# A change to a kernel

A Trainium2 kernel in raw Bass. Each change is traced through the code before it is run; then its result is given, and at the end why.

## The inputs

From the reference program:

~~~python
kernel_name = 'mk_gnn_resnorm_d2_gnn_r32_5ad580'
~~~

The reference program's inputs, by name, type and shape:

~~~text
x: float32 [3125, 64]
src: int32 [100000]
dst: int32 [100000]
edge_attr_16: float32 [100000, 16]
edge_type_4: int32 [100000]
L0_gnn_W1e: float32 [144, 64]
L0_gnn_b1e: float32 [64]
L0_gnn_W2e: float32 [64, 64]
L0_gnn_b2e: float32 [64]
L0_gnn_W1n: float32 [128, 64]
L0_gnn_b1n: float32 [64]
L0_gnn_W2n: float32 [64, 64]
L0_gnn_b2n: float32 [64]
L1_gnn_W0: float32 [4, 64, 64]
L1_gnn_root0: float32 [64, 64]
L1_gnn_b0: float32 [64]
L1_gnn_W1: float32 [4, 64, 64]
L1_gnn_root1: float32 [64, 64]
L1_gnn_b1: float32 [64]
L1_gnn_W2: float32 [4, 64, 64]
L1_gnn_root2: float32 [64, 64]
L1_gnn_b2: float32 [64]
~~~

## The kernel

This version passes the check below. Parts that the changes do not touch are left out, as marked.

~~~python
from contextlib import ExitStack
import concourse.bass as bass
from concourse import mybir
ALU = mybir.AluOpType
ACT = mybir.ActivationFunctionType
X_AXIS = mybir.AxisListType.X
F32 = mybir.dt.float32
BF16 = mybir.dt.bfloat16
I32 = mybir.dt.int32
U32 = mybir.dt.uint32
I16 = mybir.dt.int16
U16 = mybir.dt.uint16
P = 128
HID = 64
EPS = 1e-5
GT = 8
REC = HID + 4
ROW0, ROW1, PLACE, TYPE = HID, HID + 1, HID + 2, HID + 3
PER_BANK = 512 // REC
def gnn_kernel(nc, x, src, dst, edge_attr, edge_type, W1e, b1e, W2e, b2e, W1n, b1n, W2n, b2n,
               rel_w, rel_root, rel_b, out):
    N = x.shape[0]
    E, ED = edge_attr.shape
    R = rel_w[0].shape[0]
    NB = -(-N // P)
    NP = NB * P
    LAST = N - (NB - 1) * P
    EP = 125
    EC = E // EP
    EG = EC // GT
    TILES = (E + NB * (P - 1)) // P
    NG = -(-TILES // GT)
    QUADS = NG // 4
    GP = GT - 1
    LAST_TILES = TILES - (NG - 1) * GT
    BANKS = -(-NB // PER_BANK)
    CH = -(-NB // 4)
    LAYERS = 3
    assert EP * EC == E and EG % 2 == 0 and NG % 4 == 1 and GT * ED == P and R == 4
    recs = nc.dram_tensor("recs", [NG * GT * P, REC], F32, kind="Internal").ap()
    table0 = nc.dram_tensor("table0", [NP, HID], F32, kind="Internal").ap()
    table1 = nc.dram_tensor("table1", [NP * R, HID], F32, kind="Internal").ap()
    src_rows = nc.dram_tensor("src_rows", [NG, 2, P], I16, kind="Internal").ap()
    recs_by_group = recs.rearrange("(g p j) w -> p g (j w)", p=P, j=GT)
    tile_src = recs.rearrange("(g p j) w -> g p j w", p=P, j=GT)[:, :, :, ROW0:ROW0 + 1]
    def chunk(c):
        return range(4 * c, min(4 * c + 4, NB))
    with ExitStack() as ctx:
        def sb(name, shape, dt=F32):
            return ctx.enter_context(nc.sbuf_tensor(name, shape, dt))
        def ps(name, shape, dt=F32):
            return ctx.enter_context(nc.psum_tensor(name, shape, dt))
        def sem(name):
            return ctx.enter_context(nc.semaphore(name))
        ident = sb("ident", [P, P])
        ident_b = sb("ident_b", [P, P], BF16)
        ones = sb("ones", [P, P])
        before = sb("before", [P, P])
        iota_i = sb("iota_i", [P, P], I32)
# ... lines 60 to 76 left out
        b2n_c = sb("b2n_c", [HID, 1])
        w_rel = [sb(f"w_rel{l}", [HID, R + 1, HID]) for l in range(LAYERS)]
        b_rel = [sb(f"b_rel{l}", [P, HID]) for l in range(LAYERS)]
        xn = sb("xn", [P, NB, HID])
        x1 = sb("x1", [P, NB, HID])
        hn = sb("hn", [P, NB, HID])
        cat = sb("cat", [P, NP])
        dst_terms = sb("dst_terms", [P, BANKS, 512])
        terms_flat = dst_terms[:].rearrange("p a b -> p (a b)")
# ... lines 86 to 89 left out
        in_block = arena1[0:EP, 0:NB * EC // 2].bitcast(BF16).rearrange("p (k e) -> p k e", k=NB)
        y_rows = arena1[:, 0:NB * R * HID].rearrange("p (b w) -> p b w", b=NB)
        root = arena1[:, NB * R * HID:NB * (R + 1) * HID].rearrange("p (b w) -> p b w", b=NB)
        v = arena1[:, NB * (R + 1) * HID:NB * (R + 2) * HID].rearrange("p (b w) -> p b w", b=NB)
        weight = arena2[:, 0:NG * GT * R].rearrange("p (t r) -> p t r", r=R)
        def edge_row(k, dt=F32):
            return arena2[0:EP, k * EC:(k + 1) * EC].bitcast(dt)
# ... lines 97 to 137 left out
        def source_one_hot(l, s, m):
            if m == 0:
                return src_onehot[s]
            return src_onehot_early if l < LAYERS else src_onehot_late
        z = [sb(f"z{s}", [P, GT, HID]) for s in range(2)]
        src_cols = z[0][0:NG, 0:2 * P // HID, :].rearrange("g j f -> g (j f)").rearrange("g (m p) -> g m p", m=2)
# ... lines 144 to 151 left out
        sums_v = sums[:].rearrange("p (a b) -> p a b", a=BANKS)
        work = [ps(f"work{k}", [P, 512]) for k in range(4)]
        turned = work[0][:].bitcast(BF16)
        gathered_ps = [work[2 + s] for s in range(2)]
        def src_ps(l, s):
            return work[s if l > LAYERS else 1]
        def bank_blocks(c):
            return range(PER_BANK * c, min(PER_BANK * c + PER_BANK, NB))
        def bank_view(t, c, a, b):
            n = len(bank_blocks(c))
            return t[:, c, 0:n * REC].rearrange("p (i w) -> p i w", w=REC)[:, :, a:b]
# ... lines 163 to 173 left out
        dve_step = sem("dve_step")
        turn_mm = sem("turn_mm")
        turn_out = sem("turn_out")
        term_mm = sem("term_mm")
        src_terms_out = sem("src_terms_out")
        dst_terms_out = sem("dst_terms_out")
        table_stored = sem("table_stored")
        mean_ready = sem("mean_ready")
        mean_turned = sem("mean_turned")
        mean_t_out = sem("mean_t_out")
        agg_mm = sem("agg_mm")
        agg_out = sem("agg_out")
        hidden_mm = sem("hidden_mm")
        hidden_out = sem("hidden_out")
        delta_mm = sem("delta_mm")
        state_ready = sem("state_ready")
        back_mm = sem("back_mm")
        back_out = sem("back_out")
        var_ready = sem("var_ready")
        sd_ready = sem("sd_ready")
        normed = sem("normed")
        rel_mm = sem("rel_mm")
        y_out = sem("y_out")
        root_out = sem("root_out")
        layer_out = sem("layer_out")
        stored = sem("stored")
        counted = sem("counted")
        count_mm = sem("count_mm")
        off_ready = sem("off_ready")
        offsets_in = sem("offsets_in")
        ea_in = [sem(f"ea_in{s}") for s in range(2)]
        ea_turned = sem("ea_turned")
        ea_t_out = sem("ea_t_out")
        term_e_mm = sem("term_e_mm")
        rec_made = sem("rec_made")
        scatter_go = sem("scatter_go")
        rec_stored = [sem(f"rec_stored{s}") for s in range(2)]
        rec_loaded = [sem(f"rec_loaded{s}") for s in range(4)]
        rec_used = sem("rec_used")
        split_step = sem("split_step")
        split_ready = sem("split_ready")
        src_cols_in = sem("src_cols_in")
        src_rows_stored = sem("src_rows_stored")
        src_onehot_made = sem("src_onehot_made")
        src_gathered = sem("src_gathered")
# ... lines 219 to 233 left out
        def done(n, start=2):
            return n + 1 + start
        def reusable(n):
            return n + 1
        RECS = 4
        USES = [QUADS + 1, QUADS, QUADS, QUADS]
        def by_dma(l, u):
            return GP - 1 if (l < LAYERS and u == 3) or (l > LAYERS and u % 2) else GP
        def rows_of_four(l, s):
            return 16 * (by_dma(l, s) + by_dma(l, s + 2))
        def rows_of_layer(l, s):
            return rows_of_four(l, s) * QUADS + (16 * LAST_TILES if s == 0 else 0)
        def rows_landed(l, i, u, nt):
            before = sum(rows_of_layer(k, u % 2) for k in range(l)) + (16 * by_dma(l, u - 2) if u >= 2 else 0)
            return before + rows_of_four(l, u % 2) * i + 16 * min(nt, by_dma(l, u))
        def groups(eng, body):
            with eng.Fori(0, QUADS) as i:
                for u in range(4):
                    body(i, u, GP)
            body(QUADS, 0, LAST_TILES)
# ... lines 254 to 260 left out
                        body(i, u, GP)
                    ahead(i + (u + 1) // 4, (u + 1) % 4)
                    if not body_first:
                        body(i, u, GP)
            if before:
                before(QUADS, 0)
            body(QUADS, 0, LAST_TILES)
        block = ctx.enter_context(nc.Block())
        @block.sync
        def _(sp):
            for t, a in ((dst_i, dst), (src_i, src), (type_i, edge_type)):
                sp.dma_start(t, a.rearrange("(p e) -> p e", p=EP)).then_inc(edges_in, 16)
            sp.wait_ge(zeroed, 1)
            sp.dma_start(xn[:, 0:NB - 1, :],
                         x[0:(NB - 1) * P, :].rearrange("(b p) f -> p b f", p=P)).then_inc(x_in, 16)
            sp.dma_start(xn[0:LAST, NB - 1, :], x[(NB - 1) * P:N, :]).then_inc(x_in, 16)
            attr = edge_attr.rearrange("(p e) f -> p (e f)", p=EP)
            def load_attr(g, s):
                sp.wait_ge(ea_turned, g + 1)
                sp.dma_start(ea[s][:], attr[:, bass.ds(g * P, P)]).then_inc(ea_in[s], 16)
            def store_table0(l):
                sp.wait_ge(src_terms_out, CH * (l + 1))
                sp.dma_start(table0.rearrange("(b p) f -> p b f", p=P), hn[:]).then_inc(table_stored, 16)
            store_table0(0)
            sp.wait_ge(off_ready, 1)
            sp.dma_start(offsets[0:1, :], off_i[0:NG, :]).then_inc(offsets_in, 16)
            with sp.Fori(0, EG // 2) as i:
                for s in range(2):
                    load_attr(2 * i + s, s)
            for s in range(2):
                sp.wait_ge(rec_stored[s], 16 * GT * (EG // 2))
            for m in range(2):
                sp.dma_start(src_cols[:, m, :].unsqueeze(2), tile_src[:, :, GT - 1 - m, :],
                             allow_slow_non_contiguous=True).then_inc(src_cols_in, 16)
            sp.wait_ge(src_cols_cast, 1)
            sp.dma_start(src_rows, src_cols16).then_inc(src_rows_stored, 16)
            sp.wait_ge(src_rows_stored, 16)
            for l in range(2 * LAYERS):
                if 0 < l < LAYERS:
                    store_table0(l)
                if l >= LAYERS:
                    k = l - LAYERS
                    sp.wait_ge(y_out, NB * (k + 1))
                    sp.dma_start(table1.rearrange("(b p r) f -> p b (r f)", p=P, r=R),
                                 y_rows).then_inc(table_stored, 16)
                def load_group(i, u, nt, l=l):
                    g = 4 * i + u
                    sp.wait_ge(rec_used, done(l * NG + g - 4, RECS))
                    sp.dma_start(rec_in[u][:].rearrange("p j w -> p (j w)"),
                                 recs_by_group[:, bass.ds(g, 1), :].rearrange("p a w -> p (a w)")
                                 ).then_inc(rec_loaded[u], 16)
                    m = GT - by_dma(l, u)
                    sp.dma_start(src_in[u][:, 0:m, :], src_rows[bass.ds(g, 1), 0:m, :].to_broadcast([P, m, P])
                                 ).then_inc(rec_loaded[u], 16)
                groups(sp, load_group)
                if l == LAYERS:
                    sp.wait_ge(pair_zeroed, 1)
                    for k in range(1, LAYERS):
                        for m in range(2):
                            sp.dma_start(w_pair[m * HID:(m + 1) * HID, k - 1, 1 - m, :]
                                         .rearrange("i (r o) -> i r o", r=R),
                                         rel_w[k].rearrange("r i o -> i r o")).then_inc(pair_in, 16)
            sp.wait_ge(normed, 2)
            sp.dma_start(out[0:(NB - 1) * P, :].rearrange("(b p) f -> p b f", p=P),
                         hn[:, 0:NB - 1, :]).then_inc(stored, 16)
            sp.dma_start(out[(NB - 1) * P:N, :], hn[0:LAST, NB - 1, :]).then_inc(stored, 16)
            sp.wait_ge(stored, 32)
        @block.gpsimd
        def _(pool):
            pool.memset(ident[:], 0.0).then_inc(pool_step, 1)
            pool.memset(ones[:], 1.0).then_inc(pool_step, 1)
            pool.iota(iota_i[:], [[1, P]], base=0, channel_multiplier=0).then_inc(consts_made, 1)
            pool.iota(tile_i[:], [[1, GT]], base=0, channel_multiplier=GT).then_inc(consts_made, 1)
            pool.iota(node_i[:], [[P, NB]], base=0, channel_multiplier=1).then_inc(consts_made, 1)
            pool.wait_ge(pool_step, 2)
            pool.affine_select(out=ident[:], in_=ident[:], compare_op=ALU.not_equal, fill=1.0,
                               base=0, pattern=[[-1, P]], channel_multiplier=1).then_inc(consts_made, 1)
            pool.affine_select(out=before[:], in_=ones[:], compare_op=ALU.is_gt, fill=0.0,
                               base=0, pattern=[[1, P]], channel_multiplier=-1).then_inc(consts_made, 1)
            pool.wait_ge(recs_blank, 16)
            with pool.Fori(0, EG // 2) as i:
                for s in range(2):
                    pool.wait_ge(rec_made, 3 * (2 * i + s) + 9)
                    pool.sem_inc(scatter_go, 1)
                    for j in range(GT):
                        pool.indirect_dma_start(
                            recs, bass.IndirectOffsetOnAxis(ap=addr_out[s][:, j:j + 1].bitcast(U32), axis=0),
                            rec_out[s][:, j, :], None).then_inc(rec_stored[s], 16)
            for l in range(2 * LAYERS):
                pool.wait_ge(table_stored, 16 * (l + 1))
                table = table0 if l < LAYERS else table1
                field = ROW0 if l < LAYERS else ROW1
                def gather(i, u, nt, l=l):
                    n = l * NG + 4 * i + u
                    s = u % 2
                    pool.wait_ge(rec_used, done(n - 2, RECS))
                    pool.wait_ge(rec_loaded[u], 32 * (l * USES[u] + i + 1))
                    pool.sem_inc(gather_go, 1)
                    for j in range(min(nt, by_dma(l, u))):
                        pool.indirect_dma_start(
                            rows[s][:, j, :], None, table,
                            bass.IndirectOffsetOnAxis(ap=rec_in[u][:, j, field:field + 1].bitcast(U32), axis=0)
                        ).then_inc(rows_in[s], 16)
                groups(pool, gather)
        @block.scalar
        def _(act):
            act.wait_ge(zeroed, 1)
            for i in range(GT):
                act.dma_start(we8[ED * i:ED * (i + 1), i, :], W1e[2 * HID:2 * HID + ED, :]).then_inc(weights_in, 16)
            act.dma_start(w_ab[:, 0:HID], W1e[0:HID, :]).then_inc(weights_in, 16)
            act.dma_start(w_ab[:, HID:2 * HID], W1e[HID:2 * HID, :]).then_inc(weights_in, 16)
# ... lines 372 to 377 left out
            act.dma_start(b2n_c[:], b2n.rearrange("(f a) -> f a", a=1)).then_inc(weights_in, 16)
            act.dma_start(recs_by_group, no_edge[:].rearrange("p j w -> p (j w)").unsqueeze(1)
                          .to_broadcast([P, NG, GT * REC])).then_inc(recs_blank, 16)
            for l in range(LAYERS):
                act.dma_start(w_rel[l][:, 0:R, :], rel_w[l].rearrange("r i o -> i r o")).then_inc(rel_in, 16)
                act.dma_start(w_rel[l][:, R, :], rel_root[l]).then_inc(rel_in, 16)
                act.dma_start(b_rel[l][:], rel_b[l].partition_broadcast(P)).then_inc(rel_in, 16)
            def turn_state(t):
                for c in range(CH):
                    w = P * len(chunk(c))
                    act.wait_ge(turn_mm, CH * t + c + 1)
                    act.copy(cat[0:HID, 512 * c:512 * c + w], work[c % 2][0:HID, 0:w]).then_inc(turn_out, 1)
            def source_terms(l):
                for c in range(CH):
                    n = len(chunk(c))
                    act.wait_ge(term_mm, CH * l + c + 1)
                    act.copy(hn[:, 4 * c:4 * c + n, :],
                             work[c % 4][:, 0:P * n].rearrange("p (b w) -> p b w", b=n)[:, :, 0:HID]
                             ).then_inc(src_terms_out, 1)
            turn_state(0)
            source_terms(0)
            for q in (ea_t_out, onehot_out, onehot_t_out):
                act.sem_inc(q, 2)
            with act.Fori(0, EG // 2) as i:
                for s in range(2):
                    g = 2 * i + s
                    act.wait_ge(ea_turned, done(g))
                    act.wait_ge(term_e_mm, reusable(g))
                    act.copy(ea_t[s][:], work[s][:, 0:EP]).then_inc(ea_t_out, 1)
            for l in range(2 * LAYERS):
                if 0 < l < LAYERS:
                    source_terms(l)
                if l >= LAYERS:
# ... lines 411 to 416 left out
                    for b in range(NB):
                        act.wait_ge(rel_mm, NB * k + b + 1)
                        act.copy(y_rows[:, b, :], work[b % 4][:, 0:R * HID]).then_inc(y_out, 1)
                def one_hots(i, u, l=l):
                    n = l * NG + 4 * i + u
                    s = u % 2
                    if l <= LAYERS:
                        act.wait_ge(onehot_turned, done(n))
                        act.wait_ge(terms_gathered, reusable(n))
                        act.copy(onehot_t[s].rearrange("p j n -> p (j n)"), turned).then_inc(onehot_t_out, 1)
                    act.wait_ge(onehot_made, done(n))
                    act.wait_ge(summed, reusable(n))
                    act.copy(onehot[s][:], onehot_b[s][:]).then_inc(onehot_out, 1)
                def messages(i, u, nt, l=l):
                    n = l * NG + 4 * i + u
                    s = u % 2
                    if l >= LAYERS:
                        m = n - LAYERS * NG
                        act.wait_ge(src_turned, m + 1)
                        act.wait_ge(terms_gathered, reusable(n))
                        h = HID * (GT - by_dma(l, u))
                        act.copy(src_t[s][0:h, :], gathered_ps[s][0:h, HID:HID + P]).then_inc(src_t_out, 1)
                    if l < LAYERS:
                        act.wait_ge(z_ready, done(n))
                        act.activation(msg[s][:, :, 0:HID], z[s][:], ACT.Silu).then_inc(msg_ready, 1)
                staged_groups(act, one_hots, messages, body_first=l >= LAYERS)
                if l < LAYERS:
                    for c in range(CH):
                        w = P * len(chunk(c))
                        act.wait_ge(mean_turned, CH * l + c + 1)
                        act.copy(mean_t[:, 512 * c:512 * c + w], work[c % 2][0:HID + 1, 0:w]).then_inc(mean_t_out, 1)
                    for c in range(CH):
                        w = P * len(chunk(c))
                        act.wait_ge(agg_mm, CH * l + c + 1)
                        act.copy(cat[HID:P, 512 * c:512 * c + w], work[2 + c % 2][HID:P, 0:w]).then_inc(agg_out, 1)
                    for c in range(CH):
                        w = P * len(chunk(c))
                        act.wait_ge(hidden_mm, CH * l + c + 1)
                        act.activation(hidden[:, 512 * c:512 * c + w], work[c % 2][0:HID, 0:w], ACT.Silu,
                                       bias=b1n_c[:, 0:1]).then_inc(hidden_out, 1)
            act.wait_ge(var_ready, 2)
# ... lines 458 to 460 left out
        def _(pe):
# ... lines 462 to 464 left out
            def turn_state(t, nodes):
                for c in range(CH):
                    if c >= 2:
                        pe.wait_ge(turn_out, CH * t + c - 1)
                    for m, b in enumerate(chunk(c)):
                        ins = pe.transpose(work[c % 2][0:HID, m * P:(m + 1) * P], nodes[:, b, :], ident[:])
                    ins.then_inc(turn_mm, 1)
            def terms(l):
                for c in range(CH):
                    if c >= 4:
                        pe.wait_ge(src_terms_out, CH * l + c - 3)
                        pe.wait_ge(dst_terms_out, CH * l + c - 3)
                    for m, b in enumerate(chunk(c)):
                        ins = pe.matmul(work[c % 4][:, m * P:(m + 1) * P], cat[0:HID, b * P:(b + 1) * P],
                                        w_ab[:], start=True, stop=True)
                    ins.then_inc(term_mm, 1)
            turn_state(0, xn)
            pe.wait_ge(turn_out, CH)
            pe.wait_ge(counted, 1)
            pe.matmul(work[0][0:EP, 0:NB], before[0:EP, 0:EP], count[:], start=True, stop=True)
            pe.matmul(work[1][:, 0:NB], ones[0:EP, :], count[:], start=True, stop=True).then_inc(count_mm, 1)
            pe.wait_ge(dve_step, RANKED)
            pe.wait_ge(weights_in, 16 * (GT + 9))
            terms(0)
            pe.wait_ge(src_terms_out, CH)
            pe.wait_ge(dst_terms_out, CH)
            for q in (ea_turned, term_e_mm, onehot_turned, src_gathered, terms_gathered, summed):
                pe.sem_inc(q, 2)
            with pe.Fori(0, EG // 2) as i:
                for s in range(2):
                    g = 2 * i + s
                    pe.wait_ge(ea_in[s], 16 * (i + 1))
                    pe.wait_ge(ea_t_out, reusable(g))
                    pe.transpose(work[s][:, 0:EP], ea[s][:], ident[0:EP, 0:EP]).then_inc(ea_turned, 1)
                    pe.wait_ge(ea_t_out, done(g))
                    pe.wait_ge(rec_made, 3 * g + 1)
                    pe.matmul(work[2 + s][0:EP, :], ea_t[s][:], we8[:].rearrange("p i f -> p (i f)"),
                              start=True, stop=True).then_inc(term_e_mm, 1)
            pe.wait_ge(offsets_in, 16)
            pe.wait_ge(consts_cast, 1)
            pe.wait_ge(rec_made, 3 * EG + 6)
            for l in range(2 * LAYERS):
                if 0 < l < LAYERS:
                    pe.wait_ge(state_ready, CH * l)
                    terms(l)
                if l < LAYERS:
                    pe.wait_ge(src_terms_out, CH * (l + 1))
                    pe.wait_ge(dst_terms_out, CH * (l + 1))
                if l >= LAYERS:
                    k = l - LAYERS
                    if k == 0:
                        pe.wait_ge(rel_in, 16 * 3 * LAYERS)
                        pe.wait_ge(state_ready, CH * LAYERS)
                        for c in range(-(-NB // 8)):
                            if c >= 2:
                                pe.wait_ge(back_out, c - 1)
                            for m, b in enumerate(range(8 * c, min(8 * c + 8, NB))):
                                ins = pe.transpose(work[c % 2][:, m * HID:(m + 1) * HID],
                                                   cat[0:HID, b * P:(b + 1) * P], ident[0:HID, 0:HID])
                            ins.then_inc(back_mm, 1)
                        pe.wait_ge(normed, 1)
                    else:
                        pe.wait_ge(layer_out, k)
                        pe.wait_ge(pair_in, 16 * 2 * (LAYERS - 1))
                    turn_state(1 + k, x1 if k == 0 else hn)
                    pe.wait_ge(turn_out, CH * (2 + k))
                    for b in range(NB):
                        if b >= 4:
                            pe.wait_ge(y_out, NB * k + b - 3)
                            pe.wait_ge(root_out, NB * k + b - 3)
                        pe.matmul(work[b % 4][:, 0:(R + 1) * HID], cat[0:HID, b * P:(b + 1) * P],
                                  w_rel[k][:].rearrange("i r o -> i (r o)"), start=True, stop=True).then_inc(rel_mm, 1)
                    pe.wait_ge(y_out, NB * (k + 1))
                    pe.wait_ge(root_out, NB * (k + 1))
                pe.wait_ge(split_ready, l + 1)
                for a in range(BANKS):
                    pe.matmul(sums_v[:, a, :], zeros_b[:, 0:P], zeros_b[:], start=True, stop=True)
                def turn_one_hots(g, u, l=l):
                    n = l * NG + g
                    s = u % 2
                    if l > LAYERS:
                        return
                    pe.wait_ge(onehot_made, done(n))
                    pe.wait_ge(onehot_t_out, done(n - 1))
                    for j in range(GT):
                        ins = pe.transpose(turned[:, j * P:(j + 1) * P], onehot_b[s][:, j, :], ident_b[:])
                    ins.then_inc(onehot_turned, 1)
                def gather_sources(g, u, l=l):
                    n = l * NG + g
                    s = u % 2
                    pe.wait_ge(src_onehot_made, done(n))
                    pe.wait_ge(src_out, done(n - 1) if l <= LAYERS else reusable(n))
                    for m in range(GT - by_dma(l, u)):
                        source_nodes = source_one_hot(l, s, m)
                        for b in range(NB):
                            ins = pe.matmul(src_ps(l, s)[:, m * 3 * HID:(m + 1) * 3 * HID], source_nodes[:, b, :],
                                            src_split[:, b, :, :].rearrange("p k f -> p (k f)"),
                                            start=(b == 0), stop=(b == NB - 1))
                    ins.then_inc(src_gathered, 1)
                def tile_offsets(g):
                    loads[0] += 1
                    regs = [pe.alloc_register(f"off{loads[0]}_{j}") for j in range(GT)]
                    pe.load(regs, offsets[0:1, bass.ds(GT * g, GT)])
                    return regs, [pe.snap(r, min_val=0, max_val=512 * (BANKS - 1) + REC * (PER_BANK - 1))
                                  for r in regs]
                def gather_terms(g, u, l=l):
# ... lines 571 to 575 left out
                    if l <= LAYERS:
                        pe.wait_ge(onehot_t_out, done(n))
                        a, w = (0, HID) if l < LAYERS else (HID, R)
                        for j in range(GT):
                            ins = pe.matmul(gathered_ps[s][:, j * w:(j + 1) * w], onehot_t[s][:, j, :],
                                            terms_flat[:, bass.ds(off[j] + a, w)], start=True, stop=True)
                        for r in regs:
                            pe.free_register(r)
                    if l < LAYERS:
                        ins.then_inc(terms_gathered, 1)
                    else:
                        pe.wait_ge(src_out, done(n))
                        pe.transpose(gathered_ps[s][:, HID:HID + P], src_row[s][:], ident[:]).then_inc(src_turned, 1)
                def relate(g, u, l=l):
                    n = l * NG + g
                    s = u % 2
                    pe.wait_ge(src_t_out, n - LAYERS * NG + 1)
                    if by_dma(l, u) == GP:
                        pe.matmul(gathered_ps[s][:, R * HID:2 * R * HID], src_t[s][0:HID, :],
                                  w_rel[l - LAYERS][:, 0:R, :].rearrange("i r o -> i (r o)"),
                                  start=True, stop=True).then_inc(terms_gathered, 1)
                    else:
                        pe.matmul(gathered_ps[s][:], src_t[s][:],
                                  w_pair[:, l - LAYERS - 1, :, :].rearrange("i m w -> i (m w)"),
                                  start=True, stop=True).then_inc(terms_gathered, 1)
                def add_up(g, u, l=l):
                    n = l * NG + g
# ... lines 603 to 647 left out
                if l < LAYERS:
# ... lines 649 to 655 left out
                    for c in range(CH):
# ... lines 657 to 660 left out
                        pe.matmul(work[2 + c % 2][:, 0:w], w2e[:], mean_t[:, 512 * c:512 * c + w],
                                  start=True, stop=True).then_inc(agg_mm, 1)
                    for c in range(CH):
                        w = P * len(chunk(c))
# ... lines 665 to 667 left out
                        pe.matmul(work[c % 2][0:HID, 0:w], w1n[:], cat[:, 512 * c:512 * c + w],
                                  start=True, stop=True).then_inc(hidden_mm, 1)
                    for c in range(CH):
                        w = P * len(chunk(c))
# ... lines 672 to 674 left out
                        pe.matmul(work[2 + c % 2][0:HID, 0:w], w2n[:], hidden[:, 512 * c:512 * c + w],
                                  start=True, stop=True).then_inc(delta_mm, 1)
        @block.vector
        def _(dve):
            steps = [0]
            def step(ins):
                steps[0] += 1
                ins.then_inc(dve_step, 1)
                dve.wait_ge(dve_step, steps[0])
# ... lines 684 to 699 left out
            def destination_terms(l):
                for c in range(CH):
                    dve.wait_ge(src_terms_out, CH * l + c + 1)
                    for m, b in enumerate(chunk(c)):
                        at = REC * (b % PER_BANK)
                        ins = dve.tensor_copy(dst_terms[:, b // PER_BANK, at:at + HID],
                                              work[c % 4][:, m * P + HID:(m + 1) * P])
                    ins.then_inc(dst_terms_out, 1)
# ... lines 708 to 729 left out
            step(dve.tensor_tensor(passed[:], tile_f[:].unsqueeze(2).to_broadcast([P, GT, NB - 1]),
                                   tiles_end[:, 0:NB - 1].unsqueeze(1).to_broadcast([P, GT, NB - 1]), ALU.is_ge))
            step(dve.tensor_tensor(passed[:], passed[:],
                                   block_step[:].unsqueeze(1).to_broadcast([P, GT, NB - 1]), ALU.mult))
            step(dve.tensor_reduce(off_f[:], passed[:], X_AXIS, ALU.add))
            dve.tensor_copy(off_i[:], off_f[:]).then_inc(off_ready, 1)
            for k in range(NB):
                if k == NB // 2:
                    destination_terms(0)
                step(dve.tensor_tensor_scan(rank, ones_e[0:EP, :], in_block[:, k, :], first_slot[0:EP, k:k + 1],
                                            ALU.mult, ALU.add))
                step(dve.copy_predicated(slot_f, in_block[:, k, :].bitcast(U16), rank))
            step(dve.tensor_copy(slot_i, slot_f))
# ... lines 743 to 747 left out
            def make_records(g, i, s, first):
                dve.wait_ge(term_e_mm, done(g))
                if not first:
                    dve.wait_ge(rec_stored[s], 16 * GT * i)
                dve.tensor_tensor(rec_out[s][:, :, 0:HID],
                                  work[2 + s][0:EP, :].rearrange("p (j f) -> p j f", j=GT),
                                  b1e_all[0:EP, :].unsqueeze(1).to_broadcast([EP, GT, HID]),
                                  ALU.add).then_inc(rec_made, 1)
                dve.tensor_copy(rec_out[s][:, :, HID:REC].bitcast(I32),
                                meta_i[:, bass.ds(GT * g, GT), :]).then_inc(rec_made, 1)
                dve.tensor_copy(addr_out[s][:], addr[:, bass.ds(GT * g, GT)]).then_inc(rec_made, 1)
            dve.sem_inc(rec_made, 6)
            for s in range(2):
                make_records(s, 0, s, True)
            with dve.Fori(1, EG // 2) as i:
                for s in range(2):
# ... lines 764 to 769 left out
            dve.tensor_copy(src_cols16, src_cols.bitcast(I32)).then_inc(src_cols_cast, 1)
            def split(nodes):
                step(dve.tensor_copy(src_split[:, :, 0, :], nodes))
                step(dve.tensor_tensor(v, nodes, src_split[:, :, 0, :], ALU.subtract))
                step(dve.tensor_copy(src_split[:, :, 1, :], v))
                step(dve.tensor_tensor(v, v, src_split[:, :, 1, :], ALU.subtract))
                dve.tensor_copy(src_split[:, :, 2, :], v).then_inc(split_ready, 1)
            def norm(t, res):
                step(dve.tensor_reduce(stat[:, 0, :], v, X_AXIS, ALU.add))
                step(dve.tensor_scalar(stat[:, 0, :], stat[:, 0, :], 1.0 / HID, None, ALU.mult))
                step(dve.tensor_tensor(v, v, stat[:, 0, :].unsqueeze(2).to_broadcast([P, NB, HID]), ALU.subtract))
                step(dve.tensor_tensor(res[:], v, v, ALU.mult))
                dve.tensor_reduce(stat[:, 1, :], res[:], X_AXIS, ALU.add).then_inc(var_ready, 1)
                dve.wait_ge(sd_ready, t)
                step(dve.reciprocal(stat[:, 3, :], stat[:, 2, :]))
                dve.tensor_tensor(res[:], v, stat[:, 3, :].unsqueeze(2).to_broadcast([P, NB, HID]),
                                  ALU.mult).then_inc(normed, 1)
            for l in range(2 * LAYERS):
                if 0 < l < LAYERS:
                    destination_terms(l)
                if l >= LAYERS:
                    k = l - LAYERS
                    if k == 0:
                        for c in range(-(-NB // 8)):
                            n = min(8, NB - 8 * c)
                            dve.wait_ge(back_mm, c + 1)
                            dve.tensor_tensor(v[:, 8 * c:8 * c + n, :],
                                              work[c % 2][:, 0:n * HID].rearrange("p (b f) -> p b f", b=n),
                                              xn[:, 8 * c:8 * c + n, :], ALU.add).then_inc(back_out, 1)
                        dve.wait_ge(back_out, -(-NB // 8))
                        norm(1, x1)
                        dve.memset(w_pair, 0.0).then_inc(pair_zeroed, 1)
                        dve.wait_ge(rel_in, 16 * 3 * LAYERS)
                    for b in range(NB):
                        dve.wait_ge(y_out, NB * k + b + 1)
                        dve.tensor_tensor(root[:, b, :], work[b % 4][:, R * HID:(R + 1) * HID], b_rel[k][:],
                                          ALU.add).then_inc(root_out, 1)
                dve.wait_ge(src_terms_out, CH * min(l + 1, LAYERS))
                split(hn[:] if l != LAYERS else x1[:])
                def one_hots(i, u, l=l):
                    n = l * NG + 4 * i + u
                    s = u % 2
                    rec = rec_in[u]
                    dve.wait_ge(rec_loaded[u], 32 * (l * USES[u] + i + 1))
                    if l <= LAYERS:
                        dve.wait_ge(onehot_turned, reusable(n))
                    dve.wait_ge(onehot_out, reusable(n))
                    for j in range(GT):
                        ins = dve.tensor_scalar(onehot_b[s][:, j, :], iota_b[:], rec[:, j, PLACE:PLACE + 1], None,
                                                ALU.is_equal)
                    ins.then_inc(onehot_made, 1)
                    if l <= LAYERS:
                        source_one_hots(i, u)
                def source_one_hots(i, u, l=l):
                    n = l * NG + 4 * i + u
                    s = u % 2
                    dve.wait_ge(rec_loaded[u], 32 * (l * USES[u] + i + 1))
                    dve.wait_ge(src_gathered, reusable(n))
                    for m in range(GT - by_dma(l, u)):
                        ins = dve.tensor_tensor(source_one_hot(l, s, m),
                                                src_in[u][:, m:m + 1, :].to_broadcast([P, NB, P]), node_grid[:],
                                                ALU.is_equal)
                    ins.then_inc(src_onehot_made, 1)
                def source_sum(i, u, l=l):
                    m = GT - by_dma(l, u)
                    n = l * NG + 4 * i + u
                    s = u % 2
                    dve.wait_ge(src_gathered, done(n))
                    if l >= LAYERS:
                        dve.wait_ge(terms_gathered, reusable(n))
                    dve.tensor_reduce(src_row[s][:, 0:m * HID].rearrange("p (m f) -> p m f", m=m),
                                      src_ps(l, s)[:, 0:m * 3 * HID].rearrange("p (m k f) -> p m f k", m=m, k=3),
                                      X_AXIS, ALU.add).then_inc(src_out, 1)
                def messages(i, u, nt, l=l):
                    n = l * NG + 4 * i + u
                    s = u % 2
                    rec = rec_in[u]
                    types = rec[:, :, TYPE:TYPE + 1].to_broadcast([P, GT, R])
                    type_row = iota_r[:].unsqueeze(1).to_broadcast([P, GT, R])
                    dve.wait_ge(summed, reusable(n))
                    if l < LAYERS:
# ... lines 851 to 854 left out
                        nd = by_dma(l, u)
                        dve.tensor_tensor(z[s][:, 0:nd, :], rows[s][:, 0:nd, :], rec[:, 0:nd, 0:HID], ALU.add)
                        dve.wait_ge(src_out, done(n))
                        for m in range(GT - nd):
                            ins = dve.tensor_tensor(z[s][:, GT - 1 - m, :], src_row[s][:, m * HID:(m + 1) * HID],
                                                    rec[:, GT - 1 - m, 0:HID], ALU.add)
                        ins.then_inc(rec_used, 1)
                        dve.wait_ge(terms_gathered, done(n))
                        dve.wait_ge(rec_used, done(n, RECS))
                        dve.tensor_tensor(z[s][:], z[s][:], gathered_ps[s][:].rearrange("p (j f) -> p j f", j=GT),
                                          ALU.add).then_inc(z_ready, 1)
                    else:
                        k = l - LAYERS
                        m = 4 * (n - LAYERS * NG)
# ... lines 869 to 883 left out
                        dve.tensor_tensor(rows_by_type,
# ... lines 885 to 887 left out
                                          ALU.mult).then_inc(z_ready, 1)
                        dve.tensor_reduce(share[s][:], slots, X_AXIS, ALU.add).then_inc(share_step, 1)
                        dve.wait_ge(z_ready, done(n))
                        dve.tensor_reduce(msg[s][:, nd:GT, 0:HID],
                                          rows_by_type.rearrange("p (m r) f -> p m f r", r=R),
                                          X_AXIS, ALU.add).then_inc(share_step, 1)
                        dve.wait_ge(share_step, m + 3)
                        dve.wait_ge(rows_in[s], rows_landed(l, i, u, nt))
# ... lines 896 to 900 left out
                def group(i, u, nt):
                    if nt == GP:
                        one_hots(i + (u + 1) // 4, (u + 1) % 4)
                        if not (isinstance(i, int) and i == QUADS - 1 and u == 3):
                            source_one_hots(i + (u + 2) // 4, (u + 2) % 4)
                        source_sum(i + (u + 1) // 4, (u + 1) % 4)
                    messages(i, u, nt)
# ... lines 908 to 921 left out
                if l < LAYERS:
# ... lines 923 to 943 left out
                    for c in range(CH):
# ... lines 945 to 947 left out
                        dve.scalar_tensor_tensor(out=at, in0=work[2 + c % 2][0:HID, 0:w], scalar=b2n_c[:, 0:1],
                                                 in1=at, op0=ALU.add, op1=ALU.add).then_inc(state_ready, 1)
                else:
                    to = v if k == LAYERS - 1 else hn[:]
# ... lines 952 to 956 left out
                    if k < LAYERS - 1:
                        dve.tensor_scalar(hn[:], hn[:], 0.0, None, ALU.max).then_inc(layer_out, 1)
                    else:
                        step(dve.tensor_tensor(v, v, x1[:], ALU.add))
                        norm(2, hn)
RANKED = 11
_L0 = ['L0_gnn_' + n for n in ('W1e', 'b1e', 'W2e', 'b2e', 'W1n', 'b1n', 'W2n', 'b2n')]
_INS = ['x', 'src', 'dst', 'edge_attr_16', 'edge_type_4'] + _L0 + [
    f'L1_gnn_{n}{l}' for n in ('W', 'root', 'b') for l in range(3)]
def kernel(**inputs):
# ... lines 967 to 972 left out
    for name in _INS:
        a = _np.ascontiguousarray(inputs[name])
        arrays[f"in_{name}_dram"] = a
        args.append(nc.dram_tensor(f"in_{name}_dram", a.shape, _mybir.dt.from_np(a.dtype), kind="ExternalInput").ap())
    out = nc.dram_tensor("out_0_dram", args[0].shape, _mybir.dt.float32, kind="ExternalOutput").ap()
# ... lines 978 to 981 left out
~~~

## The check

Each version is built for the chip and then run in the instruction-level simulator with its race detector on. The run must end, and the outputs must be finite and agree with the reference within bounds. A version can fail by a data race, a semaphore race, a deadlock, NaN or inf, wrong values, a read of memory that it has not written, or a refusal by the build. The simulator fills memory that was never written with NaN and refuses most reads of bytes that still belong to an earlier tile. The race detector takes semaphore waits and drains, with what follows from them, as order. Queue order serves between TensorE's matmuls and transposes, except in the row-tile case below; on another engine it does not order a compute instruction's write after an earlier compute instruction's read, whatever the distance. It also counts as data races, when nothing orders them, two engines on one PSUM bank and 32-partition quadrant, reads included; two matmuls from different row tiles of one tiling mode into one bank and quadrant; and two Pool instructions in which different Q7 cores both read or both write the same 16 partitions, the cores being counted from each operand's start partition. A wait on an engine's compute instruction covers its earlier compute instructions. Most reads of SBUF or PSUM bytes last written under another tensor's name are refused, padding included.

## Change 1, to the kernel above

~~~diff
--- before.py
+++ after.py
@@ -35,6 +35,7 @@
     LAST_TILES = TILES - (NG - 1) * GT
     BANKS = -(-NB // PER_BANK)
     CH = -(-NB // 4)
+    ROOTS = -(-NB // 8)
     LAYERS = 3
     assert EP * EC == E and EG % 2 == 0 and NG % 4 == 1 and GT * ED == P and R == 4
     recs = nc.dram_tensor("recs", [NG * GT * P, REC], F32, kind="Internal").ap()
@@ -194,6 +195,7 @@
         normed = sem("normed")
         rel_mm = sem("rel_mm")
         y_out = sem("y_out")
+        root_mm = sem("root_mm")
         root_out = sem("root_out")
         layer_out = sem("layer_out")
         stored = sem("stored")
@@ -279,8 +281,11 @@
                 sp.wait_ge(ea_turned, g + 1)
                 sp.dma_start(ea[s][:], attr[:, bass.ds(g * P, P)]).then_inc(ea_in[s], 16)
             def store_table0(l):
-                sp.wait_ge(src_terms_out, CH * (l + 1))
-                sp.dma_start(table0.rearrange("(b p) f -> p b f", p=P), hn[:]).then_inc(table_stored, 16)
+                for c in range(CH):
+                    b, e = chunk(c)[0], chunk(c)[-1] + 1
+                    sp.wait_ge(src_terms_out, CH * l + c + 1)
+                    sp.dma_start(table0[b * P:e * P, :].rearrange("(b p) f -> p b f", p=P),
+                                 hn[:, b:e, :]).then_inc(table_stored, 16)
             store_table0(0)
             sp.wait_ge(off_ready, 1)
             sp.dma_start(offsets[0:1, :], off_i[0:NG, :]).then_inc(offsets_in, 16)
@@ -300,9 +305,11 @@
                     store_table0(l)
                 if l >= LAYERS:
                     k = l - LAYERS
-                    sp.wait_ge(y_out, NB * (k + 1))
-                    sp.dma_start(table1.rearrange("(b p r) f -> p b (r f)", p=P, r=R),
-                                 y_rows).then_inc(table_stored, 16)
+                    for c in range(CH):
+                        b, e = chunk(c)[0], chunk(c)[-1] + 1
+                        sp.wait_ge(y_out, NB * k + e)
+                        sp.dma_start(table1[b * P * R:e * P * R, :].rearrange("(b p r) f -> p b (r f)", p=P, r=R),
+                                     y_rows[:, b:e, :]).then_inc(table_stored, 16)
                 def load_group(i, u, nt, l=l):
                     g = 4 * i + u
                     sp.wait_ge(rec_used, done(l * NG + g - 4, RECS))
@@ -347,7 +354,7 @@
                             recs, bass.IndirectOffsetOnAxis(ap=addr_out[s][:, j:j + 1].bitcast(U32), axis=0),
                             rec_out[s][:, j, :], None).then_inc(rec_stored[s], 16)
             for l in range(2 * LAYERS):
-                pool.wait_ge(table_stored, 16 * (l + 1))
+                pool.wait_ge(table_stored, 16 * CH * (l + 1))
                 table = table0 if l < LAYERS else table1
                 field = ROW0 if l < LAYERS else ROW1
                 def gather(i, u, nt, l=l):
@@ -515,7 +522,7 @@
                     if k == 0:
                         pe.wait_ge(rel_in, 16 * 3 * LAYERS)
                         pe.wait_ge(state_ready, CH * LAYERS)
-                        for c in range(-(-NB // 8)):
+                        for c in range(ROOTS):
                             if c >= 2:
                                 pe.wait_ge(back_out, c - 1)
                             for m, b in enumerate(range(8 * c, min(8 * c + 8, NB))):
@@ -531,14 +538,20 @@
                     for b in range(NB):
                         if b >= 4:
                             pe.wait_ge(y_out, NB * k + b - 3)
-                            pe.wait_ge(root_out, NB * k + b - 3)
-                        pe.matmul(work[b % 4][:, 0:(R + 1) * HID], cat[0:HID, b * P:(b + 1) * P],
-                                  w_rel[k][:].rearrange("i r o -> i (r o)"), start=True, stop=True).then_inc(rel_mm, 1)
+                        pe.matmul(work[b % 4][:, 0:R * HID], cat[0:HID, b * P:(b + 1) * P],
+                                  w_rel[k][:, 0:R, :].rearrange("i r o -> i (r o)"),
+                                  start=True, stop=True).then_inc(rel_mm, 1)
                     pe.wait_ge(y_out, NB * (k + 1))
-                    pe.wait_ge(root_out, NB * (k + 1))
-                pe.wait_ge(split_ready, l + 1)
+                    for c in range(ROOTS):
+                        for m, b in enumerate(range(8 * c, min(8 * c + 8, NB))):
+                            ins = pe.matmul(work[c][:, m * HID:(m + 1) * HID], cat[0:HID, b * P:(b + 1) * P],
+                                            w_rel[k][:, R, :], start=True, stop=True)
+                        ins.then_inc(root_mm, 1)
                 for a in range(BANKS):
                     pe.matmul(sums_v[:, a, :], zeros_b[:, 0:P], zeros_b[:], start=True, stop=True)
+                if l >= LAYERS:
+                    pe.wait_ge(root_out, ROOTS * (k + 1))
+                pe.wait_ge(split_ready, l + 1)
                 def turn_one_hots(g, u, l=l):
                     n = l * NG + g
                     s = u % 2
@@ -790,22 +803,31 @@
                 if l >= LAYERS:
                     k = l - LAYERS
                     if k == 0:
-                        for c in range(-(-NB // 8)):
+                        for c in range(ROOTS):
                             n = min(8, NB - 8 * c)
                             dve.wait_ge(back_mm, c + 1)
                             dve.tensor_tensor(v[:, 8 * c:8 * c + n, :],
                                               work[c % 2][:, 0:n * HID].rearrange("p (b f) -> p b f", b=n),
                                               xn[:, 8 * c:8 * c + n, :], ALU.add).then_inc(back_out, 1)
-                        dve.wait_ge(back_out, -(-NB // 8))
+                        dve.wait_ge(back_out, ROOTS)
                         norm(1, x1)
                         dve.memset(w_pair, 0.0).then_inc(pair_zeroed, 1)
                         dve.wait_ge(rel_in, 16 * 3 * LAYERS)
-                    for b in range(NB):
-                        dve.wait_ge(y_out, NB * k + b + 1)
-                        dve.tensor_tensor(root[:, b, :], work[b % 4][:, R * HID:(R + 1) * HID], b_rel[k][:],
+                if l < LAYERS:
+                    dve.wait_ge(src_terms_out, CH * (l + 1))
+                elif l == LAYERS:
+                    dve.wait_ge(normed, 1)
+                else:
+                    dve.wait_ge(layer_out, k)
+                split(hn[:] if l != LAYERS else x1[:])
+                if l >= LAYERS:
+                    for c in range(ROOTS):
+                        n = min(8, NB - 8 * c)
+                        dve.wait_ge(root_mm, ROOTS * k + c + 1)
+                        dve.tensor_tensor(root[:, 8 * c:8 * c + n, :],
+                                          work[c][:, 0:n * HID].rearrange("p (b f) -> p b f", b=n),
+                                          b_rel[k][:].unsqueeze(1).to_broadcast([P, n, HID]),
                                           ALU.add).then_inc(root_out, 1)
-                dve.wait_ge(src_terms_out, CH * min(l + 1, LAYERS))
-                split(hn[:] if l != LAYERS else x1[:])
                 def one_hots(i, u, l=l):
                     n = l * NG + 4 * i + u
                     s = u % 2
~~~

### Trace

1. Hunks in order.
- `ROOTS = ceil(NB/8)`: a Python constant.
- New semaphore `root_mm`.
- `store_table0`: one DMA becomes CH DMAs over `hn[:, b:e, :]`, each behind its own `src_terms_out` count; `table_stored` gets 16*CH per layer.
- The `table1` store: CH DMAs, behind `y_out` at `NB * k + e`.
- Pool waits `16 * CH * (l + 1)`.
- PE: the back-transpose loop bound is renamed.
- PE: relation matmuls shrink to 256 columns and lose the `root_out` wait; root matmuls go to `work[c]`, eight blocks a bank; zeroing of `sums_v` moves ahead of `split_ready`; `root_out` now counts ROOTS per layer.
- DVE: split moves ahead of the root additions, with new waits; root additions read `work[c]` in batches.

2. Do the chunks cover the tables? `chunk(c)` is 4c..min(4c+4,NB)-1. Chunk 0 gives rows 0..512 of `table0` from `hn[:, 0:4, :]`; a middle chunk c=1 gives 512..1024; the last ends at NB, hence at row NP. For `table1`, chunk 0 is rows 0..2048, with (b p r) of 4, 128, 4, against `y_rows[:, 0:4, :]` of 256 columns. The last ends at NP*R. Shapes agree even for a one-block chunk.

3. Is each chunk written when its DMA reads it? ACT's `source_terms` writes `hn[:, 4 * c:4 * c + n, :]` and increments once; Sync waits `CH * l + c + 1`, exactly that copy. For y, the copy of block e-1 brings `y_out` to NB*k+e, and a wait on an ACT instruction covers its earlier ones. Later ACT copies touch other blocks, so no bytes overlap.

4. Can a chunk overwrite a table still being gathered? For `table0`, the first increment of layer l follows `term_mm`, which follows PE's `state_ready` at CH*l, which DVE raises after the previous layer's sums. Those needed the gathered rows. For `table1`, the first `y_out` of layer k follows `pe.wait_ge(layer_out, k)`, raised after all messages of k-1, which wait on `rows_in`. Ordered.

5. Can Pool's wait be met by the wrong increments? DMAs in flight on one semaphore make intermediate values ambiguous, as the Trainium skill's DMA page warns. Pool waits only for totals: with CH DMAs, layer 0 needs 16*CH, every increment issued so far. Layer 1's stores cannot issue before layer 0's gathers are consumed (step 4), so no later DMA fills the count. At l=5 the total is 96*CH, and 6*CH DMAs supply it.

6. Is the source overwritten while a store reads it? Next layer's `hn` or `y_rows` writer follows, through DVE and PE, gathers that Pool issued after the full `table_stored`. Closed. ACT lines 411 to 416 are left out; no order here needs a wait in them.

7. Relation matmuls. Blocks 0 to 3 write `work[0..3]`. Earlier users include the turn copies, closed by `turn_out` at CH*(2+k), and the previous layer's DVE reads, closed by `layer_out` k, or for k=0 by `normed` 1 after the back additions. Block 4 waits `y_out` at NB*k+1, the only reader of `work[0]` left, since DVE no longer reads columns 256..320. Block NB-1 waits NB*k+NB-4. The dropped `root_out` wait has no reader behind it.

8. Is `work[c]` in range and a bank big enough? Eight blocks of 64 fp32 are 512 columns, 2 KiB, one bank. `work` has four banks of PSUM's eight, and `sums_v` is viewed as BANKS banks beside them, so BANKS is at most 4 and NB at most 28; ROOTS is at most 4. Index 4 is not reached.

9. Do the root matmuls overwrite unread data? They follow `pe.wait_ge(y_out, NB * (k + 1))`, after every ACT read. Each has `start=True, stop=True` on its own 64 columns. Clearing has_written bits of a bank does not clear data, and nothing accumulates there. Operands `cat[0:HID, ...]` and `w_rel[k][:, R, :]` both sit on partitions 0..63, 64 by 128 and 64 by 64; the latter was loaded under `rel_in`, which PE waited on at k=0. Same row tile for all.

10. DVE's root reads: c=0 waits ROOTS*k+1, c=1 waits ROOTS*k+2, the last ROOTS*(k+1). Each wait follows the last matmul into its own bank, while PE may be in another bank. Does ACT share that bank? Its y reads precede the matmuls. The addition takes one PSUM input and one SBUF broadcast, `[P, n, HID]` on all sides; n is NB-8c at the end. Legal.

11. Next PE writes into `work`: `turn_one_hots` and the gathers sit behind `root_out` at ROOTS*(k+1), which equals DVE's ROOTS increments per layer. Final count is 3*ROOTS. Between lie only the sums matmuls, in other banks.

12. Zeroing `sums_v` before `split_ready`: what orders it after DVE's reads of the old sums? For 0<l<LAYERS PE waits `state_ready` at CH*l; for l=LAYERS at CH*LAYERS; above, `layer_out` k. Each DVE increment follows that engine's reads of sums, as far as printed lines name their use; the reads themselves are in omitted lines. At l=0 nothing printed uses sums earlier. `zeros_b`'s writer is omitted, but PE has already waited `rec_made` at 3*EG+6, plus ACT's `src_terms_out` and `consts_cast`; no constant setup is printed between those records and split. The lost cover seems unneeded.

13. Split early: does it overwrite `src_split` under PE's reads? Formerly `y_out` gave an order. Now at l=4, DVE has only its own `layer_out`. But `source_sum` for every group of layer 3, the last included, waits `src_gathered` at done(n), set by the last gather matmul. DVE has thus observed all PE readers. At l=3 the same holds for layer 2.

14. Same-engine hazards. At l=3 split reads `x1`: `dve.wait_ge(normed, 1)` covers the last write and the last read of `v`. At l=4, `layer_out` reaches 1 after the ReLU on `hn`, and k=1. At l=5, 2. Inside split, each operation is a `step` except the last, whose write to `src_split[:, :, 2, :]` nothing on DVE reads. `v` in `arena1` begins at NB*(R+1)*HID, past `root` and `y_rows`, so ACT's y copies and the stores do not touch it.

15. Root bytes: written after the previous layer's reads, ordered by `layer_out`. Their later DVE read follows `root_out` on PE, then gather semaphores back to DVE. Omitted lines could name `root_out` with an old count; the printed ones do not.

16. Deadlock? For k=1: DVE raises `layer_out`, splits, waits `root_mm`. PE needs `layer_out`, which DVE has raised, and `pair_in`, `turn_out` and `y_out`, supplied by Sync and ACT without DVE's root additions. Then `root_mm`, `root_out`, and the already raised `split_ready`. No cycle. At k=0 the norm's `sd_ready` depends only on ACT and `var_ready`.

17. The arithmetic is unchanged: root columns come from the same weights plus the same bias. The riskiest new access is the early overwrite of `src_split`, closed by `dve.wait_ge(src_gathered, done(n))`; next is the early zeroing of sums, closed by `state_ready` and `layer_out`. No fault was found; the remaining doubt lies in the omitted lines. The forecast is a pass.

Verdict before the run: it passes the check (chance of passing: 87 in 100).

### Result

The version passed the check.

## Why change 1 passed

A near version failed with a data race:

~~~text
RaceCondition: Single-core race (core 0)
READ(x1) without proper synchronization with prior op WRITE(x1) which is DVE instruction #4974, but this READ is only synchronized with DVE instructions through #4973.
Prior Instruction I-12359 : DVE TensorTensor wait:S[dve_step]>=97 out=[dt.float32@x1_set:[[1600, 128], [1, 1600]]] in=[dt.float32@arena1_set+8000:[[10240, 128], [1, 1600]], dt.float32@stat_set+75:[[100, 128], [1, 25], [0, 64]]] op=AluOpType.mult  update:S[normed]++1
Current Instruction I-12363 : DVE TensorCopy wait:S[src_terms_out]>=21 out=[dt.bfloat16@arena4_set:[[4800, 128], [192, 25], [1, 64]]] in=[dt.float32@x1_set:[[1600, 128], [1, 1600]]]  update:S[dve_step]++1
~~~

From that version to this one:

~~~diff
--- before.py
+++ after.py
@@ -814,5 +814,10 @@
                         dve.memset(w_pair, 0.0).then_inc(pair_zeroed, 1)
                         dve.wait_ge(rel_in, 16 * 3 * LAYERS)
-                dve.wait_ge(src_terms_out, CH * min(l + 1, LAYERS))
+                if l < LAYERS:
+                    dve.wait_ge(src_terms_out, CH * (l + 1))
+                elif l == LAYERS:
+                    dve.wait_ge(normed, 1)
+                else:
+                    dve.wait_ge(layer_out, k)
                 split(hn[:] if l != LAYERS else x1[:])
                 if l >= LAYERS:
~~~

The place that could most easily have broken is the first `split` after the move, at l = 3. It reads `x1`, which the last instruction of `norm(1, x1)` writes with an increment of `normed`, not through `step`.

The near version waited there for `src_terms_out` only. Its message shows that: the `x1` writer (`S[normed]++1`) is DVE #4974, and the `TensorCopy` waits `S[src_terms_out]>=21` (7 * 3) and is ordered only through #4973. This version has `dve.wait_ge(normed, 1)`, an increment that the writer itself makes. For l = 4 and 5 `dve.wait_ge(layer_out, k)` does the same for the ReLU on `hn`.

Before the change `split` came after the root loop. `y_out` there followed ACT's copy, `rel_mm`, the turned state and PE's `pe.wait_ge(normed, 1)` or `pe.wait_ge(layer_out, k)`, so the order reached DVE indirectly.

The rule comes from the message and the checker's terms: queue order on DVE is no synchronization. The Trainium skill's Vector engine page also says that the DRAIN does not make a same-engine read-after-write safe. It reports that one intervening DVE op removed the stale read; here `dve.memset(w_pair, 0.0)` stands between, so harm from this `x1` read on a chip is uncertain and not run.

The trace in hindsight. The forecast was right. Step 14 decided it: it names `dve.wait_ge(normed, 1)` for `x1` and `layer_out` 1 and 2 for `hn`, and its offset NB*(R+1)*HID is 8000 at NB = 25, as in the message. Step 17 ranks the early `src_split` write as riskiest; the near run failed on `x1`, which step 14 had closed. Steps 12, 15 and 16 rest partly on left-out lines (reads of `sums`, root reads, ACT's `sd_ready`), and step 13 on an unprinted start of each layer. The pass settles those doubts for the simulator's check only.

To carry over. When a block on the Vector engine is moved ahead of a loop whose waits ordered it indirectly, find the last writer of each operand it reads and check that a wait on that writer's own semaphore, or on something that follows from it, still precedes the read.
